# A change to a kernel

A Trainium2 kernel in Tile. Each change is traced through the code before it is run; then its result is given, and at the end why.

## The reference

~~~python
import numpy as np
import jax
import jax.numpy as jnp
def _softmax(x, axis=-1):
    return jax.nn.softmax(x, axis=axis)
def _gelu(x):
    return jax.nn.gelu(x, approximate=True)
def _silu(x):
    return jax.nn.silu(x)
def _sigmoid(x):
    return jax.nn.sigmoid(x)
def _layernorm(x, axis=-1, eps=1e-05):
    m = jnp.mean(x, axis=axis, keepdims=True)
    v = jnp.var(x, axis=axis, keepdims=True)
    return (x - m) / jnp.sqrt(v + eps)
def _scatter_add(tgt, idx, src, axis=0):
    return tgt.at[idx].add(src)
def _segment_sum(src, seg, n):
    return jax.ops.segment_sum(src, seg, n)
kernel_name = 'mk_adaln_ffn_d1_seqx_r4_e85548'
def setup_inputs(seed: int=0):
    np.random.seed(seed)
    _w = jnp.asarray
    def _rec_inputs():
        import jax
        import jax.numpy as jnp
        _rk = jax.random.key(seed)
        x = 7.971e-05 + 1 * jax.random.normal(jax.random.fold_in(_rk, 1), (16, 256, 256), jnp.float32)
        _lenS = 256 - jax.random.randint(jax.random.fold_in(_rk, 7), (16,), 0, max(1, 256 // 4) + 1, jnp.int32)
        _lenS2 = 256 - jax.random.randint(jax.random.fold_in(_rk, 8), (16,), 0, max(1, 256 // 4) + 1, jnp.int32)
        itok_B_0_6 = jax.random.randint(jax.random.fold_in(_rk, 11), (16,), 0, 7, jnp.int32)
        return (x, itok_B_0_6)
    x, itok_B_0_6 = _rec_inputs()
    def _L0_cond_setup():
        import jax, jax.numpy as jnp
        import numpy as np
        N_PROFILES = 8
        HIDDEN = 256
        BOTTLENECK = 128
        EPS = 1e-05
        key = jax.random.key(seed)
        ks = jax.random.split(key, 8)
        B, S, H, K, P = (16, 512, HIDDEN, BOTTLENECK, N_PROFILES)
        down_w = jax.random.normal(ks[0], (P, H, K), dtype=jnp.float32) * (1.0 / np.sqrt(H))
        down_b = jax.random.normal(ks[1], (P, K), dtype=jnp.float32) * 0.01
        up_w = jax.random.normal(ks[2], (P, K, H), dtype=jnp.float32) * (1.0 / np.sqrt(K))
        up_b = jax.random.normal(ks[3], (P, H), dtype=jnp.float32) * 0.01
        ln_g = jnp.ones((P, H), dtype=jnp.float32)
        ln_b = jnp.zeros((P, H), dtype=jnp.float32)
        hidden = jax.random.normal(ks[4], (B, S, H), dtype=jnp.float32)
        profile_ids = jax.random.randint(ks[5], (B,), 0, P)
        return {'hidden': hidden, 'profile_ids': profile_ids, 'down_w': down_w, 'down_b': down_b, 'up_w': up_w, 'up_b': up_b, 'ln_g': ln_g, 'ln_b': ln_b}
    _L0_cond_all = _L0_cond_setup()
    _L0_cond_in = {k: v for k, v in _L0_cond_all.items() if k in ('down_w', 'down_b', 'up_w', 'up_b', 'ln_g', 'ln_b')}
    del _L0_cond_all
    def _L0_ffn_setup():
        import jax, jax.numpy as jnp
        import numpy as np
        TOP_K = 2
        def _mlp(x, w1, b1, w2, b2):
            h = jax.nn.gelu(jnp.einsum('bsd,di->bsi', x, w1) + b1)
            return jnp.einsum('bsi,id->bsd', h, w2) + b2
        key = jax.random.key(seed)
        ks = jax.random.split(key, 8)
        B, S, D, I, E = (2, 512, 256, 1024, 8)
        s_in = 1.0 / np.sqrt(D)
        s_mid = 1.0 / np.sqrt(I)
        return {'x': jax.random.normal(ks[0], (B, S, D), jnp.float32), 'gate_w': jax.random.normal(ks[1], (D, E), jnp.float32) * s_in, 'gate_b': jnp.zeros((E,), jnp.float32), 'sh_w1': jax.random.normal(ks[2], (D, I), jnp.float32) * s_in, 'sh_b1': jnp.zeros((I,), jnp.float32), 'sh_w2': jax.random.normal(ks[3], (I, D), jnp.float32) * s_mid, 'sh_b2': jnp.zeros((D,), jnp.float32), 'ew1': jax.random.normal(ks[4], (E, D, I), jnp.float32) * s_in, 'eb1': jnp.zeros((E, I), jnp.float32), 'ew2': jax.random.normal(ks[5], (E, I, D), jnp.float32) * s_mid, 'eb2': jnp.zeros((E, D), jnp.float32)}
    _L0_ffn_all = _L0_ffn_setup()
    _L0_ffn_in = {k: v for k, v in _L0_ffn_all.items() if k in ('gate_w', 'gate_b', 'sh_w1', 'sh_b1', 'sh_w2', 'sh_b2', 'ew1', 'eb1', 'ew2', 'eb2')}
    del _L0_ffn_all
    return {'x': x, 'itok_B_0_6': itok_B_0_6, 'L0_cond_down_w': _L0_cond_in['down_w'], 'L0_cond_down_b': _L0_cond_in['down_b'], 'L0_cond_up_w': _L0_cond_in['up_w'], 'L0_cond_up_b': _L0_cond_in['up_b'], 'L0_cond_ln_g': _L0_cond_in['ln_g'], 'L0_cond_ln_b': _L0_cond_in['ln_b'], 'L0_ffn_gate_w': _L0_ffn_in['gate_w'], 'L0_ffn_gate_b': _L0_ffn_in['gate_b'], 'L0_ffn_sh_w1': _L0_ffn_in['sh_w1'], 'L0_ffn_sh_b1': _L0_ffn_in['sh_b1'], 'L0_ffn_sh_w2': _L0_ffn_in['sh_w2'], 'L0_ffn_sh_b2': _L0_ffn_in['sh_b2'], 'L0_ffn_ew1': _L0_ffn_in['ew1'], 'L0_ffn_eb1': _L0_ffn_in['eb1'], 'L0_ffn_ew2': _L0_ffn_in['ew2'], 'L0_ffn_eb2': _L0_ffn_in['eb2']}
def reference(x, itok_B_0_6, L0_cond_down_w, L0_cond_down_b, L0_cond_up_w, L0_cond_up_b, L0_cond_ln_g, L0_cond_ln_b, L0_ffn_gate_w, L0_ffn_gate_b, L0_ffn_sh_w1, L0_ffn_sh_b1, L0_ffn_sh_w2, L0_ffn_sh_b2, L0_ffn_ew1, L0_ffn_eb1, L0_ffn_ew2, L0_ffn_eb2):
    import jax
    import jax.numpy as jnp
    def _L0_cond_ref(hidden, profile_ids, down_w, down_b, up_w, up_b, ln_g, ln_b):
        import jax, jax.numpy as jnp
        import numpy as np
        N_PROFILES = 8
        HIDDEN = 256
        BOTTLENECK = 128
        EPS = 1e-05
        Wd = down_w[profile_ids]
        bd = down_b[profile_ids][:, None]
        Wu = up_w[profile_ids]
        bu = up_b[profile_ids][:, None]
        g = ln_g[profile_ids][:, None]
        b = ln_b[profile_ids][:, None]
        z = jax.nn.relu(jnp.einsum('bsh,bhk->bsk', hidden, Wd) + bd)
        y = hidden + jnp.einsum('bsk,bkh->bsh', z, Wu) + bu
        mu = jnp.mean(y, axis=-1, keepdims=True)
        var = jnp.mean(jnp.square(y - mu), axis=-1, keepdims=True)
        return (y - mu) * jax.lax.rsqrt(var + EPS) * g + b
    def _L0_ffn_ref(x, gate_w, gate_b, sh_w1, sh_b1, sh_w2, sh_b2, ew1, eb1, ew2, eb2):
        import jax, jax.numpy as jnp
        import numpy as np
        TOP_K = 2
        def _mlp(x, w1, b1, w2, b2):
            h = jax.nn.gelu(jnp.einsum('bsd,di->bsi', x, w1) + b1)
            return jnp.einsum('bsi,id->bsd', h, w2) + b2
        E = ew1.shape[0]
        router_probs = jax.nn.softmax(jnp.einsum('bsd,de->bse', x, gate_w) + gate_b, axis=-1)
        expert_values, expert_indices = jax.lax.top_k(router_probs, k=TOP_K)
        expert_values = expert_values / (jnp.sum(expert_values, axis=-1, keepdims=True) + 1e-09)
        h = jax.nn.gelu(jnp.einsum('bsd,edi->bsei', x, ew1) + eb1)
        all_outputs = jnp.einsum('bsei,eid->bsed', h, ew2) + eb2
        one_hot = jax.nn.one_hot(expert_indices, E, dtype=x.dtype)
        weights_E = (one_hot * expert_values[..., None]).sum(axis=2)
        moe_out = jnp.einsum('bse,bsed->bsd', weights_E, all_outputs)
        return x + _mlp(x, sh_w1, sh_b1, sh_w2, sh_b2) + moe_out
    x = x + _L0_ffn_ref(_L0_cond_ref(x, itok_B_0_6, L0_cond_down_w, L0_cond_down_b, L0_cond_up_w, L0_cond_up_b, L0_cond_ln_g, L0_cond_ln_b), L0_ffn_gate_w, L0_ffn_gate_b, L0_ffn_sh_w1, L0_ffn_sh_b1, L0_ffn_sh_w2, L0_ffn_sh_b2, L0_ffn_ew1, L0_ffn_eb1, L0_ffn_ew2, L0_ffn_eb2)
    return x
_drawn_inputs = setup_inputs
def setup_inputs(seed=0):
    import zlib
    import numpy as np
    out = dict(_drawn_inputs(seed))
    spreads = {'L0_cond_ln_g': (1.0, 0.2),
     'L0_cond_ln_b': (0.0, 0.1),
     'L0_ffn_gate_b': (0.0, 0.1),
     'L0_ffn_sh_b1': (0.0, 0.1),
     'L0_ffn_sh_b2': (0.0, 0.1),
     'L0_ffn_eb1': (0.0, 0.339),
     'L0_ffn_eb2': (0.0, 0.1)}
    factors = {'L0_cond_down_b': 3.595, 'L0_cond_up_b': 3.505}
    for name, (base, spread) in spreads.items():
        noise = np.random.default_rng([zlib.crc32(name.encode()), seed]).standard_normal(out[name].shape)
        drawn = base * np.exp(spread * noise) if base else spread * noise
        out[name] = jnp.asarray(drawn.astype(out[name].dtype))
    for name, factor in factors.items():
        out[name] = (out[name] * factor).astype(out[name].dtype)
    return out
~~~

## The kernel

This version passes the check below.

~~~python
from contextlib import ExitStack
import concourse.bass as bass
import concourse.tile as tile
from concourse import mybir
from concourse.bass import ds
from concourse.masks import make_identity
from concourse._compat import with_exitstack
F32 = mybir.dt.float32
F16 = mybir.dt.float16
BF16 = mybir.dt.bfloat16
I32 = mybir.dt.int32
AF = mybir.ActivationFunctionType
ALU = mybir.AluOpType
AX = mybir.AxisListType
PSUM = bass.MemoryType.PSUM
DRAM = bass.MemoryType.DRAM
P = 128
NB = 16
S = 256
D = 256
FF = 1024
E = 8
NT = NB * S
NTILE = NT // P
NC = FF // P
KC = D // P
BLK = 256
NBLK = (2 * NT + E * (BLK - 1)) // BLK
NDYN = NBLK - E
NV = E * NT + NDYN * BLK
NBUF = 3
GRPS = (4, 4, 4, 4, 4, 4, 4, 4)
G0 = tuple(sum(GRPS[:g]) for g in range(len(GRPS) + 1))
TG = 1024
P0_AT = 5
RATIO = 1.3
N_ACT = 8
N_TAB = 4
N_AHEAD = 24
ALT = (3, 5, 7)
MANUAL = ('SP',)
SCAT = 2
MID = ()
O_W1 = 0
O_W2 = 2 * KC * FF
WCOLS = O_W2 + 2 * NC * D
TAILF = 11 + D
EXP_MASK = 0x7F800000
S_BITS = float((127 + 14 + 127) << 23)
R_BITS = float(14 << 23)
LN_EPS = 1e-5
RSQRT_SEED = float(0x5F3759DF)
@with_exitstack
def adapter_moe_kernel(
    ctx: ExitStack,
    tc: tile.TileContext,
    x: bass.AP,
    xT: bass.AP,
    ids: bass.AP,
    adp: bass.AP,
    rows: bass.AP,
    lngb: bass.AP,
    gate_w: bass.AP,
    gate_b: bass.AP,
    ew: bass.AP,
    eb2: bass.AP,
    sb2: bass.AP,
    out: bass.AP,
):
    nc = tc.nc
    keep = ctx.enter_context(tc.tile_pool(name="keep", bufs=1))
    hp = ctx.enter_context(tc.tile_pool(name="hp", bufs=2))
    dp = ctx.enter_context(tc.tile_pool(name="dp", bufs=1, space=DRAM))
    ps_a = ctx.enter_context(tc.tile_pool(name="ps_a", bufs=3, space=PSUM))
    ps_y = ctx.enter_context(tc.tile_pool(name="ps_y", bufs=2, space=PSUM))
    ps_t = ctx.enter_context(tc.tile_pool(name="ps_t", bufs=3, space=PSUM))
    scr = dp.tile([E, P, WCOLS], F16, tag="scr", name="scr")
    scrt = dp.tile([E, P, TAILF], F32, tag="scrt", name="scrt")
    xrow = dp.tile([NT, 2 * D], F16, tag="xrow", name="xrow")
    idx = dp.tile([NV, 1], I32, tag="idx", name="idx")
    yrow = dp.tile([2 * NT + NV, D], F32, tag="yrow", name="yrow")
    def const(shape, dt, name):
        return keep.tile(shape, dt, tag=name, name=name)
    base = const([P, NTILE, D], F32, "base")
    xlnT = const([P, NB, 2, KC, S], F16, "xlnT")
    wsh = const([P, WCOLS], F16, "wsh")
    tsh = const([P, 11], F32, "tsh")
    L = const([P, NTILE, E], F32, "L")
    oh = const([P, 2, NTILE, E], F32, "oh")
    m1 = const([P, NTILE], F32, "m1")
    sli = const([P, 2, NTILE], I32, "sli")
    tst = [const([P, TAILF], F32, f"tst{i}") for i in range(NBUF)]
    ident = const([P, P], F16, "ident")
    make_identity(nc, ident)
    def pow2_scales(m, s_bits, r_bits):
        n = m.shape[1]
        e = hp.tile([P, n], I32, tag=f"p2e{n}", name=f"p2e{n}")
        nc.vector.tensor_scalar(m, m, 1e-18, None, ALU.max)
        nc.vector.tensor_scalar(e, m.bitcast(I32), EXP_MASK, None, ALU.bitwise_and)
        nc.vector.tensor_scalar(s_bits.bitcast(I32), e, -1.0, S_BITS, ALU.mult, ALU.add)
        nc.vector.tensor_scalar(r_bits.bitcast(I32), e, R_BITS, None, ALU.subtract)
    def allmax(dst, src):
        nc.gpsimd.partition_all_reduce(dst, src, P, bass.bass_isa.ReduceOp.max)
    ids_sb = const([1, NB], I32, "ids_sb")
    gw32 = const([P, KC, E], F32, "gw32")
    gb_t = const([P, 32], F32, "gb_t")
    sb2_b = const([P, D], F32, "sb2_b")
    gateb_b = const([P, E], F32, "gateb_b")
    amx0 = const([P, 3], F32, "amx0")
    amx = const([P, 3], F32, "amx")
    hbound = const([P, 1], F32, "hbound")
    mx = const([P, 2], F32, "mx")
    sx = const([P, 2], F32, "sx")
    rx = const([P, 2], F32, "rx")
    rlog = const([P, 1], F32, "rlog")
    gw = const([P, 2, KC, E], F16, "gw")
    def x_scales():
        nc.vector.tensor_reduce(amx0[:, 0:1], gb_t[:, 0:16], AX.X, ALU.max, apply_absolute_value=True)
        nc.vector.tensor_reduce(amx0[:, 1:2], gb_t[:, 16:32], AX.X, ALU.max, apply_absolute_value=True)
        nc.vector.tensor_reduce(amx0[:, 2:3], gw32, AX.XY, ALU.max, apply_absolute_value=True)
        allmax(amx, amx0)
        nc.vector.tensor_tensor(hbound, amx[:, 0:1], amx[:, 1:2], ALU.add)
        nc.vector.tensor_scalar(hbound, hbound, 256.0, None, ALU.mult)
        nc.vector.tensor_scalar(mx[:, 0:1], amx[:, 0:1], 16.0, amx[:, 1:2], ALU.mult, ALU.add)
        nc.vector.tensor_copy(mx[:, 1:2], amx[:, 2:3])
        pow2_scales(mx, sx, rx)
        nc.vector.tensor_tensor(rlog, rx[:, 0:1], rx[:, 1:2], ALU.mult)
        nc.vector.tensor_scalar(gw[:, 0], gw32, sx[:, 1:2], None, ALU.mult)
        nc.vector.scalar_tensor_tensor(
            gw[:, 1], gw32, sx[:, 1:2], gw[:, 0], ALU.mult, ALU.subtract
        )
    pooled = []
    def anchor(ins):
        pooled[:] = [getattr(ins, "ins", ins)]
    def rsqrt(pool, r, var, n):
        V = nc.vector
        t = pool.tile([P, n], F32, tag=f"rs_t{n}", name="rs_t")
        a = pool.tile([P, n], F32, tag=f"rs_a{n}", name="rs_a")
        V.tensor_scalar(a, var, LN_EPS, None, ALU.add)
        yield
        V.tensor_scalar(
            r.bitcast(I32), a.bitcast(I32), -0.5, RSQRT_SEED, ALU.mult, ALU.add
        )
        yield
        for _ in range(3):
            V.scalar_tensor_tensor(t, r, -0.5, r, ALU.mult, ALU.mult)
            yield
            V.tensor_tensor(t, t, a, ALU.mult)
            yield
            V.scalar_tensor_tensor(r, t, 1.5, r, ALU.add, ALU.mult)
            yield
    half = const([P, 2], F32, "half")
    nc.gpsimd.memset(half, 0.5)
    warm = const([P, 2], F32, "warm")
    def mlp_steps(xin, w, tail, evac, act_hi=False):
        hh = hp.tile([P, 2, NC, BLK], F16, tag="hh", name="hh")
        w1 = w[:, O_W1 : O_W1 + 2 * KC * FF].rearrange("p (l k f) -> p l k f", l=2, k=KC)
        w2 = w[:, O_W2 : O_W2 + 2 * NC * D].rearrange("p (l c d) -> p l c d", l=2, c=NC)
        st = {}
        def g1(c):
            if c % 4 == 0:
                st["h"] = hp.tile([P, 4, BLK], F32, tag="h32", name="h32")
            h32 = st["h"]
            pa = ps_a.tile([P, BLK], F32, tag="pa", name="pa")
            seq = [(wl, xl, k) for k in range(KC) for wl, xl in ((0, 0), (0, 1), (1, 0))]
            for i, (wl, xl, k) in enumerate(seq):
                nc.tensor.matmul(
                    pa,
                    w1[:, wl, k, c * P : (c + 1) * P],
                    xin[:, xl, k, :],
                    start=i == 0,
                    stop=i == len(seq) - 1,
                )
            nc.scalar.activation(
                h32[:, c % 4, :],
                pa,
                AF.Gelu_apprx_tanh,
                bias=tail[:, c : c + 1],
                scale=tail[:, 8:9],
            )
            if c % 4 == 3:
                hi = hh[:, 0, c - 3 : c + 1, :]
                if act_hi:
                    nc.scalar.activation(hi, h32, AF.Copy, scale=tail[:, 9:10])
                else:
                    nc.vector.tensor_scalar(hi, h32, tail[:, 9:10], None, ALU.mult)
                later.append(
                    lambda: nc.vector.scalar_tensor_tensor(
                        hh[:, 1, c - 3 : c + 1, :], h32, tail[:, 9:10], hi,
                        ALU.mult, ALU.subtract,
                    )
                )
        def g2(c):
            if c == 0:
                st["py"] = ps_y.tile([P, 2, D], F32, tag="py", name="py")
            py = st["py"]
            t = c // 4
            seq = [
                (hl, wl, k)
                for k in range((c % 4) * 2, (c % 4) * 2 + 2)
                for hl, wl in ((0, 0), (0, 1), (1, 0))
            ]
            for i, (hl, wl, k) in enumerate(seq):
                mm = nc.tensor.matmul(
                    py[:, t, :],
                    hh[:, hl, k, t * P : (t + 1) * P],
                    w2[:, wl, k, :],
                    start=c % 4 == 0 and i == 0,
                    stop=c % 4 == 3 and i == len(seq) - 1,
                )
                last_mm[:] = [getattr(mm, "ins", mm)]
            if c == 7:
                later.append(lambda: evac(py))
        return g1, g2
    pend = []
    last_mm = []
    later = []
    def settle(n):
        for f in later[:n]:
            f()
        del later[:n]
    def unit_steps(unit):
        g1, g2 = unit
        prev = pend.pop() if pend else None
        pend.append(g2)
        for c in range(NC):
            n = len(later)
            g1(c)
            settle(n)
            yield
            if prev is not None:
                n = len(later)
                prev(c)
                settle(n)
                if c == NC - 1:
                    settle(9)
                yield
    def run_unit(unit):
        for _ in unit_steps(unit):
            pass
    def flush():
        g2 = pend.pop()
        settle(9)
        for c in range(NC):
            g2(c)
        settle(9)
    def shared_unit(b, act_hi=False):
        def evac(py):
            dst = base[:, 2 * b : 2 * b + 2, :]
            nc.vector.scalar_tensor_tensor(dst, py, tsh[:, 10:11], dst, ALU.mult, ALU.add)
        return mlp_steps(xlnT[:, b], wsh, tsh, evac, act_hi)
    wst = []
    junk = [xlnT[:, NB - 2 : NB].rearrange("p b l k s -> p (b l k s)")]
    def alloc_wst(pool):
        i = len(wst)
        wst.append(pool.tile([P, WCOLS], F16, tag=f"wst{i}", name=f"wst{i}", bufs=1))
    def prep_half(e, h):
        n = 2056 - 8 * h
        if e in ALT:
            o = 2 * 1024 + h * 2 * 2056
            t = xlnT.rearrange("p b l k s -> p (b l k s)")[:, o : o + 2 * n].bitcast(F32)
        else:
            t = wp.tile([P, 2056], F32, tag="wf", name="wf", bufs=2)
        nc.sync.dma_start(t[:, 0:n], ew[e, :, h * 2056 : h * 2056 + n])
        return t
    def prep_load(e):
        return [prep_half(e, h) for h in range(2)]
    class Prep:
        def __init__(self, e, wf):
            self.e, self.wf = e, wf
            self.m0 = wp.tile([P, 3], F32, tag="m0", name="m0")
            self.m = wp.tile([P, 3], F32, tag="m", name="m")
            self.sc = wp.tile([P, 3], F32, tag="sc", name="sc")
            self.rc = wp.tile([P, 3], F32, tag="rc", name="rc")
            self.tl = wp.tile([P, 11], F32, tag="tl", name="tl")
        def square(self, h):
            o = 2 * h
            nc.scalar.activation(
                junk[0], self.wf[h][:, 0:2048], AF.Square, accum_out=self.m0[:, o : o + 1]
            )
        def bmax(self):
            nc.vector.tensor_reduce(
                self.m0[:, 1:2], self.wf[0][:, 2048:2056], AX.X, ALU.max,
                apply_absolute_value=True,
            )
        def root(self, h):
            m0, o = self.m0, 2 * h
            nc.gpsimd.tensor_tensor(m0[:, o : o + 1], m0[:, o : o + 1], half[:, 0:1], ALU.pow)
        def reduce(self, lo, hi):
            allmax(self.m[:, lo:hi], self.m0[:, lo:hi])
        def hscale(self):
            m = self.m
            nc.vector.tensor_scalar(m[:, 1:2], m[:, 0:1], hbound, m[:, 1:2], ALU.mult, ALU.add)
        def scales(self, lo, hi):
            pow2_scales(self.m[:, lo:hi], self.sc[:, lo:hi], self.rc[:, lo:hi])
        def tail1(self, tl):
            nc.vector.tensor_copy(tl[:, 0:8], self.wf[0][:, 2048:2056])
            nc.vector.tensor_tensor(tl[:, 8:9], rx[:, 0:1], self.rc[:, 0:1], ALU.mult)
            nc.vector.tensor_copy(tl[:, 9:10], self.sc[:, 1:2])
        def tail2(self, tl):
            rc = self.rc
            nc.vector.tensor_tensor(tl[:, 10:11], rc[:, 1:2], rc[:, 2:3], ALU.mult)
        def scale_steps(self):
            self.square(0)
            yield
            self.square(1)
            yield
            self.bmax()
            nc.gpsimd.tensor_tensor(
                self.m0[:, 0:3:2], self.m0[:, 0:3:2], half, ALU.pow
            )
            self.reduce(0, 3)
            yield
            self.hscale()
            self.scales(0, 3)
            self.tail1(self.tl)
            self.tail2(self.tl)
            yield
        def weights(self):
            return wsh if self.e == E else wst[self.e % NBUF]
        def hi(self, h):
            w, o = self.weights(), (O_W1, O_W2)[h]
            nc.scalar.activation(
                w[:, o : o + 2048], self.wf[h][:, 0:2048], AF.Copy,
                scale=self.sc[:, 2 * h : 2 * h + 1],
            )
        def lo(self, h):
            w, o = self.weights(), (O_W1, O_W2)[h]
            nc.vector.scalar_tensor_tensor(
                w[:, o + 2048 : o + 4096], self.wf[h][:, 0:2048],
                self.sc[:, 2 * h : 2 * h + 1], w[:, o : o + 2048], ALU.mult, ALU.subtract,
            )
        def split_steps(self):
            e, tail = self.e, tst[self.e % NBUF]
            nc.vector.tensor_copy(tail[:, 0:11], self.tl)
            nc.sync.dma_start(tail[:, 11 : 11 + D], eb2[e : e + 1, :].partition_broadcast(P))
            for h in range(2):
                self.hi(h)
                yield
                self.lo(h)
                yield
        def steps(self):
            yield from self.scale_steps()
            yield from self.split_steps()
    def run(steps):
        for _ in steps:
            pass
    def store_split(e):
        for o in (O_W1, O_W2):
            nc.sync.dma_start(scr[e, :, o : o + 4096], wst[e % NBUF][:, o : o + 4096])
        nc.sync.dma_start(scrt[e], tst[e % NBUF])
    def adapter_load(ap, b, early=None):
        xt = ap.tile([P, 2, D], F32, tag="xt", name="xt", bufs=6)
        nc.sync.dma_start(xt, x[b * S : (b + 1) * S, :].rearrange("(t p) d -> p t d", p=P))
        xTt = ap.tile([P, KC, S], F32, tag="xTt", name="xTt", bufs=4)
        nc.sync.dma_start(xTt, xT[b])
        if early is not None:
            early()
        pid = nc.sync.value_load(ids_sb[0:1, b : b + 1], min_val=0, max_val=7)
        wa = ap.tile([P, 513], F32, tag="wa", name="wa", bufs=4)
        nc.sync.dma_start(wa, adp[ds(pid, 1)].rearrange("o p f -> (o p) f"))
        rw = ap.tile([P, 3, D], F32, tag="rw", name="rw", bufs=6)
        nc.sync.dma_start(
            rw.rearrange("p r d -> p (r d)"), rows[ds(pid, 1), :].partition_broadcast(P)
        )
        return xt, xTt, wa, rw
    def adapter_x(ap, loaded):
        y, xTt, wa, rw = loaded
        anchor(nc.gpsimd.tensor_tensor(y, y, rw[:, 0:1, :].broadcast_to([P, 2, D]), ALU.add))
        return y, xTt, wa, rw
    def adapter_z(ap, loaded):
        y, xTt, wa, rw = loaded
        pz = ps_t.tile([P, S], F32, tag="pt", name="pz")
        for k in range(KC):
            nc.tensor.matmul(
                pz, wa[:, k * P : (k + 1) * P], xTt[:, k, :], start=k == 0, stop=k == KC - 1
            )
        zT = ap.tile([P, S], F32, tag="zT", name="zT")
        return zT, lambda: nc.scalar.activation(zT, pz, AF.Relu, bias=wa[:, 512:513])
    def adapter_up(loaded, zT):
        wa = loaded[2]
        py = ps_t.tile([P, 2, D], F32, tag="pt", name="pya")
        for t in range(2):
            nc.tensor.matmul(
                py[:, t, :], zT[:, t * P : (t + 1) * P], wa[:, 256:512], start=True, stop=True
            )
        return py
    def adapter_stats(ap, loads, pys):
        n = len(loads)
        st = ap.tile([P, 2 * n, 6], F32, tag=f"st{n}", name="st")
        mv = ap.tile([P, 2 * n, 2], F32, tag=f"mv{n}", name="mv")
        rstd = ap.tile([P, 2 * n], F32, tag=f"rstd{n}", name="rstd")
        for i in range(n):
            y = loads[i][0]
            nc.vector.tensor_tensor(y, pys[i], y, ALU.add)
            yield 600
            for t in range(2):
                nc.vector.bn_stats(st[:, 2 * i + t, :], y[:, t, :])
                yield 335
        for j in range(2 * n):
            nc.vector.bn_aggr(mv[:, j, :], st[:, j, :])
            yield
        yield from rsqrt(ap, rstd, mv[:, :, 1], 2 * n)
        for i in range(n):
            y, xTt, wa, rw = loads[i]
            yield (rw, y, mv[:, 2 * i : 2 * i + 2, :], rstd[:, 2 * i : 2 * i + 2])
    def adapter_ln(b, st):
        rw, y, mv, rstd = st
        xn = base[:, 2 * b : 2 * b + 2, :]
        for t in range(2):
            nc.vector.scalar_tensor_tensor(
                y[:, t, :], y[:, t, :], mv[:, t, 0:1], rw[:, 1, :], ALU.subtract, ALU.mult
            )
            yield 396
        for t in range(2):
            nc.vector.scalar_tensor_tensor(
                xn[:, t, :], y[:, t, :], rstd[:, t : t + 1], rw[:, 2, :], ALU.mult, ALU.add
            )
            yield 396
    def adapter_hi(ap, b):
        hl = ap.tile([P, 2, 2, D], F16, tag="hl", name="hl")
        xn = base[:, 2 * b : 2 * b + 2, :]
        nc.scalar.activation(hl[:, :, 0, :], xn, AF.Copy, scale=sx[:, 0:1])
        return hl
    def adapter_lo(b, hl):
        xn = base[:, 2 * b : 2 * b + 2, :]
        ins = nc.vector.scalar_tensor_tensor(
            hl[:, :, 1, :], xn, sx[:, 0:1], hl[:, :, 0, :], ALU.mult, ALU.subtract
        )
        nc.sync.dma_start(
            xrow[b * S : (b + 1) * S, :].rearrange("(t p) f -> p t f", p=P),
            hl.rearrange("p t l d -> p t (l d)"),
        )
        return getattr(ins, "ins", ins)
    def adapter_T(b, hl):
        pt = ps_t.tile([P, 2, KC, S], F16, tag="pt", name="ptx")
        for t in range(2):
            for l in range(2):
                for k in range(KC):
                    nc.tensor.transpose(
                        pt[:, l, k, t * P : (t + 1) * P],
                        hl[:, t, l, k * P : (k + 1) * P],
                        ident,
                    )
        return lambda: nc.scalar.activation(xlnT[:, b], pt, AF.Copy)
    def gate(b):
        pg = ps_t.tile([P, 2, E], F32, tag="pt", name="pg")
        for t in range(2):
            tok = slice(t * P, (t + 1) * P)
            seq = [(xl, wl, k) for k in range(KC) for xl, wl in ((0, 0), (0, 1), (1, 0))]
            for i, (xl, wl, k) in enumerate(seq):
                nc.tensor.matmul(
                    pg[:, t, :], xlnT[:, b, xl, k, tok], gw[:, wl, k, :],
                    start=i == 0, stop=i == len(seq) - 1,
                )
        return lambda: nc.vector.scalar_tensor_tensor(
            L[:, 2 * b : 2 * b + 2, :], pg, rlog,
            gateb_b.unsqueeze(1).broadcast_to([P, 2, E]), ALU.mult, ALU.add,
        )
    def iota_f(n, name, base=0, step=1, cm=0, dt=F32):
        ti = const([P, n], I32, name + "_i")
        nc.gpsimd.iota(ti, pattern=[[step, n]], base=base, channel_multiplier=cm)
        if dt is I32:
            return ti
        tf = const([P, n], dt, name)
        nc.vector.tensor_copy(tf, ti)
        return tf
    rev8 = iota_f(E, "rev8", base=E, step=-1)
    vbase = iota_f(E, "vbase", step=NT)
    iota128 = iota_f(P, "iota128", dt=F16)
    iota_p = iota_f(1, "iota_p", cm=1)
    tokid = iota_f(2 * NTILE, "tokid", step=P, cm=1, dt=I32)
    ltri = const([P, P], F16, "ltri")
    nc.vector.tensor_scalar(ltri, iota128, iota_p, None, ALU.is_gt)
    ones = const([P, P], F16, "ones")
    nc.vector.memset(ones, 1.0)
    mc = const([P, len(GRPS) + 1, E], F16, "mc")
    nc.vector.memset(mc[:, 0, :], 0.0)
    def route_top(rp, g):
        V = nc.vector
        j0, GRP = G0[g], GRPS[g]
        TJ = [P, GRP, E]
        js = slice(j0, j0 + GRP)
        rev_b = rev8.unsqueeze(1).broadcast_to(TJ)
        def rt(shape, dt, name):
            return rp.tile(shape, dt, tag=name, name=name)
        def first_max(src, m, o):
            i = rt([P, GRP], F32, "imax")
            t = rt(TJ, F32, "fm")
            V.tensor_reduce(m, src, AX.X, ALU.max)
            yield
            V.tensor_tensor(t, src, m.unsqueeze(2).broadcast_to(TJ), ALU.is_ge)
            yield
            V.tensor_tensor(t, t, rev_b, ALU.mult)
            yield
            V.tensor_reduce(i, t, AX.X, ALU.max)
            yield
            V.tensor_tensor(o, rev_b, i.unsqueeze(2).broadcast_to(TJ), ALU.is_equal)
            yield
        Lg = L[:, js, :]
        yield from first_max(Lg, m1[:, js], oh[:, 0, js, :])
        L2 = rt(TJ, F32, "L2")
        V.scalar_tensor_tensor(L2, oh[:, 0, js, :], -3.0e38, Lg, ALU.mult, ALU.add)
        yield
        m2 = rt([P, GRP], F32, "m2")
        yield from first_max(L2, m2, oh[:, 1, js, :])
        M = rt(TJ, F16, "M")
        V.tensor_tensor(M, oh[:, 0, js, :], oh[:, 1, js, :], ALU.add)
        yield
        ms = rt([P, E], F32, "ms")
        V.tensor_reduce(ms, M.rearrange("p j e -> p e j"), AX.X, ALU.add)
        yield
        V.tensor_tensor(mc[:, g + 1, :], mc[:, g, :], ms, ALU.add)
        yield
        yield M
    def route(rp, g):
        for v in route_top(rp, g):
            if v is not None:
                M = v
            yield None
        yield from route_slots(rp, g, M)
    def route_slots(rp, g, M):
        V = nc.vector
        j0, GRP = G0[g], GRPS[g]
        TJ = [P, GRP, E]
        js = slice(j0, j0 + GRP)
        def rt(shape, dt, name):
            return rp.tile(shape, dt, tag=name, name=name)
        pr = ps_t.tile(TJ, F32, tag="pt", name="pr")
        nc.tensor.matmul(pr, ltri, M, start=True, stop=False)
        for j in range(GRP - 1):
            n = GRP - 1 - j
            nc.tensor.matmul(
                pr[:, j + 1 :, :], ones, M[:, j : j + 1, :].broadcast_to([P, n, E]),
                start=False, stop=False,
            )
        nc.tensor.matmul(
            pr, ones, mc[:, g : g + 1, :].broadcast_to(TJ), start=False, stop=True
        )
        slot = rt(TJ, F32, "slot")
        V.tensor_tensor(slot, pr, vbase.unsqueeze(1).broadcast_to(TJ), ALU.add)
        yield
        t2 = rt([P, 2, GRP, E], F32, "t2")
        V.tensor_tensor(
            t2, oh[:, :, js, :], slot.unsqueeze(1).broadcast_to([P, 2, GRP, E]), ALU.mult
        )
        yield
        sl = rt([P, 2, GRP], F32, "sl")
        V.tensor_reduce(sl, t2, AX.X, ALU.add)
        yield
        V.tensor_copy(sli[:, :, js], sl)
        yield
        todo.extend((c, j) for j in range(j0, j0 + GRP) for c in range(2))
    todo = []
    def scatter_ids(n):
        for _ in range(min(n, len(todo))):
            c, j = todo.pop(0)
            with tc.issue_after(pooled[0]):
                ins = nc.gpsimd.indirect_dma_start(
                    out=idx[:, :],
                    out_offset=bass.IndirectOffsetOnAxis(ap=sli[:, c, j : j + 1], axis=0),
                    in_=tokid[:, c * NTILE + j : c * NTILE + j + 1],
                    in_offset=None,
                )
            apart("isc", ins)
    def apart(group, ins):
        ins = getattr(ins, "ins", ins)
        tc.declare_no_dep(ins, group=group, reason="rows of the scatters differ")
        tc.add_to_no_dep_group(group, ins)
    meta = const([P, 2, NDYN], I32, "meta")
    itab = const([P, 2, NBLK], I32, "itab")
    gtab = const([P, 2, NBLK], I32, "gtab")
    NTH = NT // BLK
    thr = iota_f(NTH, "thr", step=BLK)
    io8 = iota_f(E, "io8")
    ios = iota_f(NDYN, "ios")
    q1 = const([P, 1], F32, "q1")
    nc.vector.tensor_scalar(q1, iota_p, float(E), None, ALU.subtract)
    isdyn = const([P, 1], F32, "isdyn")
    nc.vector.tensor_scalar(isdyn, iota_p, float(E), None, ALU.is_ge)
    stat_row = const([P, 1], F32, "stat_row")
    nc.vector.tensor_scalar(stat_row, iota_p, float(E), float(NTH), ALU.is_lt, ALU.mult)
    nc.vector.tensor_tensor(stat_row, stat_row, iota_p, ALU.mult)
    vrow = const([P, E], F32, "vrow")
    nc.vector.tensor_scalar(vrow, vbase, 1.0 / BLK, 1.0, ALU.mult, ALU.add)
    ident32 = const([P, P], F32, "ident32")
    nc.vector.tensor_copy(ident32, ident)
    counted = []
    def block_table(rp, ahead):
        V = nc.vector
        def rt(shape, dt, name):
            return rp.tile(shape, dt, tag=name, name=name)
        pc = ps_t.tile([P, E], F32, tag="pt", name="pc")
        mm = nc.tensor.matmul(pc, ones, mc[:, len(GRPS), :], start=True, stop=True)
        counted.append(getattr(mm, "ins", mm))
        cnt = rt([P, E], F32, "cnt")
        V.tensor_copy(cnt, pc)
        c1 = rt([P, E, NTH], F32, "c1")
        V.tensor_tensor(
            c1,
            cnt.unsqueeze(2).broadcast_to([P, E, NTH]),
            thr.unsqueeze(1).broadcast_to([P, E, NTH]),
            ALU.is_gt,
        )
        nb = rt([P, E], F32, "nb")
        V.tensor_reduce(nb, c1[:, :, 1:], AX.X, ALU.add)
        ea = rt([P, E], F32, "ea")
        eb = rt([P, E], F32, "eb")
        V.tensor_copy(ea, nb)
        ends, dst = ea, eb
        for sh in (1, 2, 4):
            V.tensor_copy(dst[:, 0:sh], ends[:, 0:sh])
            V.tensor_tensor(dst[:, sh:], ends[:, sh:], ends[:, : E - sh], ALU.add)
            ends, dst = dst, ends
        off = rt([P, E], F32, "off")
        V.tensor_tensor(off, nb, ends, ALU.subtract)
        V.tensor_tensor(off, off, vrow, ALU.add)
        ce = rt([P, E], F32, "ce")
        ebp = rt([P, 1], F32, "ebp")
        row = rt([P, 1], F32, "row")
        inv = rt([P, 1], F32, "inv")
        rowi = rt([P, 1], I32, "rowi")
        V.tensor_scalar(ce, ends, q1, None, ALU.is_le)
        V.tensor_reduce(ebp, ce, AX.X, ALU.add)
        V.scalar_tensor_tensor(ce, io8, ebp, off, ALU.is_equal, ALU.mult)
        V.tensor_reduce(row, ce, AX.X, ALU.add)
        V.tensor_scalar(inv, ebp, float(E), float(E * NTH), ALU.is_equal, ALU.mult)
        V.tensor_tensor(row, row, inv, ALU.add)
        V.tensor_scalar(row, row, q1, isdyn, ALU.add, ALU.mult)
        V.tensor_scalar(row, row, stat_row, float(NV // BLK - 1), ALU.add, ALU.min)
        V.tensor_copy(rowi, row)
        itT = rt([P, BLK], I32, "itT")
        nc.gpsimd.indirect_dma_start(
            out=itT[:, :],
            out_offset=None,
            in_=idx.rearrange("(r c) o -> r (c o)", c=BLK),
            in_offset=bass.IndirectOffsetOnAxis(ap=rowi[:, 0:1], axis=0),
        )
        itf = rt([P, BLK], F32, "itf")
        V.tensor_copy(itf, itT)
        with tc.issue_after(counted[0]):
            ahead()
        pi = ps_t.tile([P, 2, P], F32, tag="pt", name="pi")
        with tc.issue_after(last_mm[0]):
            for t in range(2):
                nc.tensor.transpose(pi[:, t, :], itf[:, t * P : (t + 1) * P], ident32)
        V.tensor_copy(itab, pi[:, :, 0:NBLK])
        V.tensor_scalar(gtab, itab, NT - 1, None, ALU.bitwise_and)
        TD = [P, NDYN, E]
        c2 = rt(TD, F32, "c2")
        V.tensor_tensor(
            c2,
            ends.unsqueeze(1).broadcast_to(TD),
            ios.unsqueeze(2).broadcast_to(TD),
            ALU.is_le,
        )
        ext = rt([P, NBUF + NDYN], F32, "ext")
        V.tensor_copy(ext[:, 0:NBUF], io8[:, E - NBUF : E])
        V.tensor_reduce(ext[:, NBUF:], c2, AX.X, ALU.add)
        V.tensor_scalar(ext[:, NBUF:], ext[:, NBUF:], float(E - 1), None, ALU.min)
        chg = rt([P, NDYN], F32, "chg")
        V.tensor_tensor(chg, ext[:, NBUF:], ext[:, 0:NDYN], ALU.not_equal)
        V.tensor_copy(meta[:, 0, :], ext[:, NBUF:])
        V.tensor_copy(meta[:, 1, :], chg)
    w1t = const([P, NTILE], F32, "w1t")
    w2t = const([P, NTILE], F32, "w2t")
    def top2_weights(rp):
        V = nc.vector
        T8 = [P, NTILE, E]
        def rt(shape, name):
            return rp.tile(shape, F32, tag=name, name=name, bufs=1)
        tmp = rt(T8, "tmp")
        ex = rt(T8, "ex")
        V.tensor_tensor(tmp, L, m1.unsqueeze(2).broadcast_to(T8), ALU.subtract)
        nc.scalar.activation(ex, tmp, AF.Exp)
        rs = rt([P, NTILE], "rs")
        V.tensor_reduce(rs, ex, AX.X, ALU.add)
        V.reciprocal(rs, rs)
        pv = rt([P, 2, NTILE], "pv")
        for c in range(2):
            V.tensor_tensor(tmp, ex, oh[:, c], ALU.mult)
            V.tensor_reduce(pv[:, c, :], tmp, AX.X, ALU.add)
            V.tensor_tensor(pv[:, c, :], pv[:, c, :], rs, ALU.mult)
        den = rt([P, NTILE], "den")
        V.tensor_tensor(den, pv[:, 0, :], pv[:, 1, :], ALU.add)
        V.tensor_scalar(den, den, 1e-9, None, ALU.add)
        V.reciprocal(den, den)
        V.tensor_tensor(w1t, pv[:, 0, :], den, ALU.mult)
        V.tensor_tensor(w2t, pv[:, 1, :], den, ALU.mult)
    alloc_wst(keep)
    wp = ctx.enter_context(tc.tile_pool(name="wp", bufs=2))
    with tc.tile_pool(name="ap", bufs=2) as ap, tc.tile_pool(name="rp", bufs=1) as rp:
        fill = xlnT[:, NB - 3].rearrange("p l k s -> p (l k s)").bitcast(I32)[:, 0 : NV // P]
        nc.gpsimd.iota(fill, pattern=[[1, NV // P]], base=2 * NT, channel_multiplier=NV // P)
        def shared_steps():
            for b in range(NB):
                for _ in unit_steps(shared_unit(b, act_hi=b < N_ACT)):
                    yield False
                yield True
        fillers = shared_steps()
        clock = {"pe": 0.0, "dve": 0.0}
        delayed = []
        def at(k, f):
            delayed.append([k, f])
            return delayed[-1]
        def force(d):
            if d in delayed:
                delayed.remove(d)
                d[1]()
        def substep():
            next(fillers)
            clock["pe"] += 650
            clock["dve"] += 190
            scatter_ids(SCAT)
            for d in list(delayed):
                d[0] -= 1
                if d[0] <= 0:
                    delayed.remove(d)
                    d[1]()
        def dve(ns):
            clock["dve"] += ns
            while clock["pe"] < clock["dve"] * RATIO:
                substep()
        def pe(ns, k=0):
            clock["pe"] += ns
            for _ in range(k):
                substep()
        def merge(*gens):
            res = [[] for _ in gens]
            live = list(range(len(gens)))
            while live:
                for g in list(live):
                    v = next(gens[g], "end")
                    if v == "end":
                        live.remove(g)
                    elif v is None or isinstance(v, int):
                        dve(v or 75)
                    else:
                        res[g].append(v)
            return res
        def chain(*gens):
            for g in gens:
                yield from g
        def call(f, ns=75):
            f()
            yield ns
        def whole_unit():
            while not next(fillers, True):
                pass
        ET = mybir.EngineType
        ALLE = {ET.SP, ET.PE, ET.DVE, ET.Activation}
        ld, hl, ys = {}, {}, {}
        with tc.manual_schedule(engines=ALLE | {ET.Pool}):
            nc.scalar.activation(warm, half, AF.Gelu_apprx_tanh)
            nc.sync.dma_start(ids_sb, ids)
            def first():
                nc.sync.dma_start(gb_t, lngb)
                nc.sync.dma_start(gw32, gate_w)
            ld[0] = adapter_load(ap, 0, first)
            wf = [prep_half(E, 0)]
            ld[1] = adapter_load(ap, 1)
            wf.append(prep_half(E, 1))
            nc.sync.dma_start(gateb_b, gate_b.partition_broadcast(P))
            nc.sync.dma_start(idx.rearrange("(p c) o -> p (c o)", p=P), fill)
            ld[2] = adapter_load(ap, 2)
            ld[3] = adapter_load(ap, 3)
            x_scales()
            def up(b):
                z, f = adapter_z(ap, ld[b])
                f()
                return adapter_up(ld[b], z)
            def now(gen):
                return [v for v in gen if not (v is None or isinstance(v, int))]
            adapter_x(ap, ld[0])
            py = up(0)
            ps = Prep(E, wf)
            ps.square(0)
            (ys[0],) = now(adapter_stats(ap, [ld[0]], [py]))
            ps.bmax()
            ps.root(0)
            ps.reduce(0, 2)
            now(adapter_ln(0, ys.pop(0)))
            hl[0] = adapter_hi(ap, 0)
            py = up(1)
            ps.square(1)
            ps.hscale()
            ps.scales(0, 2)
            adapter_lo(0, hl[0])
            adapter_x(ap, ld[1])
            ps.root(1)
            ps.reduce(2, 3)
            ps.hi(0)
            adapter_T(0, hl[0])()
            ps.tail1(tsh)
            ps.lo(0)
            ps.scales(2, 3)
            ps.tail2(tsh)
            (ys[1],) = now(adapter_stats(ap, [ld[1]], [py]))
            ps.hi(1)
            now(adapter_ln(1, ys.pop(1)))
            hl[1] = adapter_hi(ap, 1)
            ps.lo(1)
            started = adapter_lo(1, hl[1])
            adapter_x(ap, ld[2])
            adapter_x(ap, ld[3])
        with tc.manual_schedule(engines={ET.SP}):
            NP = NB // 2
            lev, pys, preps = [], [], None
            def rest(n):
                for _ in range(n):
                    yield 0
            def ups(bs, n):
                yield from rest(n)
                zs = []
                for b in bs:
                    z, f = adapter_z(ap, ld[b])
                    pe(1708)
                    zs.append((b, z, at(2, f)))
                    yield 0
                yield from rest(3)
                for b, z, d in zs:
                    force(d)
                    pys.append(adapter_up(ld[b], z))
                    pe(1708)
                    yield 0
            def norm(bs, n):
                yield from rest(n)
                for i, b in enumerate(bs):
                    for j, ns in enumerate(adapter_ln(b, ys[b])):
                        yield ns
                        if i and j == 1:
                            hl[bs[0]] = adapter_hi(ap, bs[0])
                adapter_lo(bs[0], hl[bs[0]])
                yield 663
                hl[bs[1]] = adapter_hi(ap, bs[1])
                yield from rest(3)
                adapter_lo(bs[1], hl[bs[1]])
                yield 663
            def prep_calls():
                for _ in range(3):
                    yield from rest(4)
                    next(preps, None)
                    yield 0
            def step(p):
                nonlocal lev, pys, preps
                if p + 1 < NP:
                    for b in (2 * p + 2, 2 * p + 3):
                        ld[b] = adapter_load(ap, b)
                        adapter_x(ap, ld[b])
                if p == P0_AT:
                    preps = Prep(0, prep_load(0)).steps()
                if p == 1:
                    at(1, adapter_T(1, hl[1]))
                    pe(856, 1)
                for f in lev:
                    f()
                lev = []
                segs = []
                if p < NP:
                    segs.append(None)
                if 4 * (p - 1) in G0[1:] and p - 2 < NP:
                    g = G0.index(4 * (p - 1)) - 1
                    segs.append(route(rp, g))
                if 1 < p and p - 1 < NP:
                    segs.append(norm((2 * p - 2, 2 * p - 1), 7 if p < NP else 0))
                if p + 1 < NP:
                    segs.append(ups((2 * p + 2, 2 * p + 3), 9))
                if preps is not None:
                    segs.append(prep_calls())
                old = pys
                pys = []
                if p < NP:
                    segs[0] = adapter_stats(ap, [ld[2 * p], ld[2 * p + 1]], old)
                res = merge(*segs)
                if p < NP:
                    ys[2 * p], ys[2 * p + 1] = res[0]
                if p - 1 < NP:
                    ds_ = []
                    if p > 1:
                        for b in (2 * p - 2, 2 * p - 1):
                            ds_.append(at(1, adapter_T(b, hl[b])))
                            pe(856, 1)
                    pe(0, 1)
                    for d in ds_:
                        force(d)
                    for b in (2 * p - 2, 2 * p - 1):
                        lev.append(gate(b))
                        pe(300)
                if preps is not None:
                    next(preps, None)
            with tc.issue_after(started):
                merge(ups((2, 3), 0))
                step(1)
            for p in range(2, NP + 3):
                step(p)
            while delayed:
                substep()
            print("A used", clock)
            if preps is not None:
                run(preps)
            scatter_ids(99)
            nc.sync.dma_start(sb2_b, sb2.partition_broadcast(P))
            def ahead():
                for _ in range(N_AHEAD):
                    next(fillers)
            block_table(rp, ahead)
        with tc.issue_after(counted[0]):
            for _ in range(N_TAB):
                whole_unit()
    junk[0] = xlnT[:, 0:2].rearrange("p b l k s -> p (b l k s)")
    cp = ctx.enter_context(tc.tile_pool(name="cp", bufs=3))
    alloc_wst(cp)
    alloc_wst(cp)
    last_gather = []
    def block_gather(s):
        xg = cp.tile([P, 2, 2 * D], F16, tag="xg", name="xg", bufs=4)
        for t in range(2):
            ins = nc.gpsimd.indirect_dma_start(
                out=xg[:, t, :],
                out_offset=None,
                in_=xrow[:, :],
                in_offset=bass.IndirectOffsetOnAxis(ap=gtab[:, t, s : s + 1], axis=0),
            )
        last_gather[:] = [getattr(ins, "ins", ins)]
        return xg
    def block_weights(s):
        q = s - E
        e = nc.sync.value_load(meta[0:1, 0, q : q + 1], min_val=0, max_val=E - 1)
        chg = nc.sync.value_load(meta[0:1, 1, q : q + 1], min_val=0, max_val=1)
        kw = dict(cond=chg, cond_hint=False)
        src = scr[ds(e, 1)].rearrange("o p f -> (o p) f")
        w = wst[s % NBUF]
        nc.sync.dma_start(tst[s % NBUF], scrt[ds(e, 1)].rearrange("o p f -> (o p) f"), **kw)
        for lo in (O_W1, O_W2):
            nc.sync.dma_start(w[:, lo : lo + 4096], src[:, lo : lo + 4096], **kw)
    def block_T(xg):
        pt = ps_t.tile([P, 2, KC, BLK], F16, tag="pt", name="ptg")
        for t in range(2):
            for l in range(2):
                for k in range(KC):
                    o = l * D + k * P
                    nc.tensor.transpose(
                        pt[:, l, k, t * P : (t + 1) * P], xg[:, t, o : o + P], ident
                    )
        xgT = cp.tile([P, 2, KC, BLK], F16, tag="xgT", name="xgT", bufs=2)
        nc.vector.tensor_copy(xgT, pt)
        return xgT
    def block_unit(s, xgT):
        tail = tst[s % NBUF]
        def evac(py):
            ysb = cp.tile([P, 2, D], F32, tag="ysb", name="ysb", bufs=2)
            nc.vector.scalar_tensor_tensor(
                ysb, py, tail[:, 10:11],
                tail[:, 11 : 11 + D].unsqueeze(1).broadcast_to([P, 2, D]),
                ALU.mult, ALU.add,
            )
            for t in range(2):
                ins = nc.gpsimd.indirect_dma_start(
                    out=yrow[:, :],
                    out_offset=bass.IndirectOffsetOnAxis(ap=itab[:, t, s : s + 1], axis=0),
                    in_=ysb[:, t, :],
                    in_offset=None,
                )
                apart("ysc", ins)
        return mlp_steps(xgT, wst[s % NBUF], tail, evac)
    def combine_load(g):
        yl = wst[g % NBUF].bitcast(F32).rearrange("p (c j d) -> p c j d", c=2, d=D)
        for c in range(2):
            r0 = c * NT + g * TG
            nc.sync.dma_start(
                yl[:, c], yrow[r0 : r0 + TG, :].rearrange("(j p) d -> p j d", p=P)
            )
        return yl
    def combine(b, yl):
        for t in range(2):
            j = 2 * b + t
            for c, w in ((0, w1t), (1, w2t)):
                nc.vector.scalar_tensor_tensor(
                    base[:, j, :], yl[:, c, j % (TG // P), :], w[:, j : j + 1], base[:, j, :],
                    ALU.mult, ALU.add,
                )
        nc.sync.dma_start(
            out[b * S : (b + 1) * S, :].rearrange("(t p) d -> p t d", p=P),
            base[:, 2 * b : 2 * b + 2, :],
        )
    def add_x(b):
        xr = cp.tile([P, 2, D], F32, tag="xr", name="xr", bufs=2)
        nc.sync.dma_start(xr, x[b * S : (b + 1) * S, :].rearrange("(t p) d -> p t d", p=P))
        bb = base[:, 2 * b : 2 * b + 2, :]
        nc.gpsimd.tensor_tensor(bb, bb, xr, ALU.add)
        nc.gpsimd.tensor_tensor(bb, bb, sb2_b.unsqueeze(1).broadcast_to([P, 2, D]), ALU.add)
    with tc.manual_schedule(engines={ET.SP}):
        xg = {s: block_gather(s) for s in range(3)}
        run(Prep(1, prep_load(1)).steps())
        nxt = Prep(2, prep_load(2))
        store_split(0)
        store_split(1)
        run(nxt.scale_steps())
        xgT = {0: block_T(xg.pop(0))}
        for s in range(NBLK):
            if s + 3 < NBLK:
                xg[s + 3] = block_gather(s + 3)
            for n, _ in enumerate(unit_steps(block_unit(s, xgT.pop(s)))):
                if n == 6 and s + 1 < NBLK:
                    xgT[s + 1] = block_T(xg.pop(s + 1))
            e = s + 2
            if e < E:
                if e + 1 < E:
                    wf = prep_load(e + 1)
                run(nxt.split_steps())
                store_split(e)
                if e + 1 < E:
                    nxt = Prep(e + 1, wf)
                    run(nxt.scale_steps())
            elif e < NBLK:
                block_weights(e)
            if s in MID:
                whole_unit()
            if s == 12:
                top2_weights(cp)
            if s > 12 and s - 13 < NB:
                with tc.issue_after(last_gather[0]):
                    add_x(s - 13)
        with tc.issue_after(last_mm[0]):
            for _ in fillers:
                pass
            flush()
            yl = {g: combine_load(g) for g in range(NBUF)}
            for b in range(NB):
                g = b * S // TG
                if b * S % TG == 0 and g not in yl:
                    yl[g] = combine_load(g)
                combine(b, yl[g])
def _layout(i):
    import numpy as np
    a = {k: np.asarray(v) for k, v in i.items()}
    x = a["x"]
    pre, ffn = "L0_cond_", "L0_ffn_"
    wd = a[pre + "down_w"].reshape(8, KC, P, P).transpose(0, 2, 1, 3).reshape(8, P, KC * P)
    adp = np.concatenate([wd, a[pre + "up_w"], a[pre + "down_b"][:, :, None]], axis=2)
    rows = np.concatenate([a[pre + "up_b"], a[pre + "ln_g"], a[pre + "ln_b"]], axis=1)
    lngb = np.concatenate(
        [a[pre + "ln_g"].reshape(P, 16), a[pre + "ln_b"].reshape(P, 16)], axis=1
    )
    w1 = np.concatenate([a[ffn + "ew1"], a[ffn + "sh_w1"][None]])
    w2 = np.concatenate([a[ffn + "ew2"], a[ffn + "sh_w2"][None]])
    b1 = np.concatenate([a[ffn + "eb1"], a[ffn + "sh_b1"][None]])
    n = E + 1
    ew = np.concatenate(
        [
            w1.reshape(n, KC, P, FF).transpose(0, 2, 1, 3).reshape(n, P, KC * FF),
            b1.reshape(n, NC, P).transpose(0, 2, 1),
            w2.reshape(n, NC, P, D).transpose(0, 2, 1, 3).reshape(n, P, NC * D),
        ],
        axis=2,
    )
    return {
        "x": x.reshape(NT, D),
        "xT": x.reshape(NB, S, KC, P).transpose(0, 3, 2, 1),
        "ids": a["itok_B_0_6"].reshape(1, NB),
        "adp": adp,
        "rows": rows,
        "lngb": lngb,
        "gate_w": a[ffn + "gate_w"].reshape(KC, P, E).transpose(1, 0, 2),
        "gate_b": a[ffn + "gate_b"].reshape(1, E),
        "ew": ew,
        "eb2": a[ffn + "eb2"],
        "sb2": a[ffn + "sh_b2"].reshape(1, D),
    }
def kernel(**inputs):
    import numpy as _np
    import concourse.bacc as _bacc
    import concourse.tile as _tile
    from concourse import mybir as _mybir
    from concourse.bass_utils import run_bass_kernel_spmd as _run
    nc = _bacc.Bacc("TRN2", target_bir_lowering=False, num_devices=1)
    arrays, args = {}, []
    for name, a in _layout(inputs).items():
        a = _np.ascontiguousarray(a)
        arrays[f"in_{name}_dram"] = a
        args.append(
            nc.dram_tensor(
                f"in_{name}_dram", a.shape, _mybir.dt.from_np(a.dtype), kind="ExternalInput"
            ).ap()
        )
    args.append(nc.dram_tensor("out_0_dram", (NT, D), F32, kind="ExternalOutput").ap())
    with _tile.TileContext(nc) as tc:
        adapter_moe_kernel(tc, *args)
    r = _run(nc, [arrays], core_ids=[0])
    return r.results[0]["out_0_dram"].reshape(NB, S, D)
~~~

## The check

Each version is built for the chip and then run in the instruction-level simulator with its race detector on. The run must end, and the outputs must be finite and agree with the reference within bounds. A version can fail by a data race, a semaphore race, a deadlock, NaN or inf, wrong values, a read of memory that it has not written, or a refusal by the build. The simulator fills memory that was never written with NaN and refuses most reads of bytes that still belong to an earlier tile. Tile gives a tile its slot at its first write; tiles of one tag take their slots in the order in which the code first writes them, while other ready work may be reordered; a deadlock over slots is found when the kernel is built.

## Change 1, to the kernel above

~~~diff
--- before.py
+++ after.py
@@ -35,8 +35,8 @@
 P0_AT = 5
 RATIO = 1.3
 N_ACT = 8
-N_TAB = 4
-N_AHEAD = 24
+N_TAB = 2
+N_AHEAD = 16
 ALT = (3, 5, 7)
 MANUAL = ('SP',)
 SCAT = 2
~~~

### Trace

1. One hunk, two constants. `N_TAB` 4 to 2 alters `for _ in range(N_TAB): whole_unit()`. `N_AHEAD` 24 to 16 alters `ahead()` in `block_table`. Both set how far `fillers` advances before the block phase. The shared units read `xlnT[:, b]` and `wsh`, update `base`, and use tags pa, py, hh, h32.

2. Yields per unit. Unit 0 has no `prev`: 8 False plus one True, 9 yields. Later units give 16 False plus True, 17. The total is 9 + 15·17 = 264. With `MID = ()`, whatever remains runs at `for _ in fillers: pass`, after the block loop. The change takes 8 yields and two whole units off the early part.

3. What overwrites `xlnT` in the block phase? `junk[0] = xlnT[:, 0:2]` covers batches 0 and 1. For e in `ALT`, `o = 2 * 1024 + h * 2 * 2056`, in f16 elements, 1024 per batch. h=0 covers 2048..6159. h=1 has o = 6160, n = 2048, and covers 6160..10255. Batch 9 is 9216..10239, and batch 10 begins at 10240. So batches 2 to 9 and the first 16 elements of batch 10 receive fp32 weight bytes. The first such write is `prep_load(3)` at s = 0. Units 0 to 10 must have their g1 steps written before it. A later unit reads `xin[:, xl, k, :]` after the DMA in program order, and Tile orders it so, without a race.

4. Yield index needed. Unit b ≥ 1 starts after 9 + 17(b−1) yields; unit 10 starts at 162, and its last g1 is yield 162 + 15 = 177. Let A be the substeps of the adapter phase. After `ahead` the position is A + N_AHEAD. Each `whole_unit` ends on a True, at positions 9, 26, ..., 179 (unit 10), 196, 213. The new code needs the second True after A + 16 to be at least 179, so A + 16 ≥ 145, A ≥ 129. The old code needed A + 24 ≥ 111, A ≥ 87, so its passing decides nothing here.

5. Estimate of A from the clocks. Each substep adds 650 to pe and 190 to dve. The condition pe ≥ 1.3·dve gains 650 − 247 = 403 per substep. An int 0 yield counts `v or 75`, 75.
- `adapter_stats`, n = 2: 1200 + 1340 + 4·75 + 11·75 = 3665.
- `norm`: 7·75 + 8·396 + 663 + 225 + 663 = 5244; 4719 at p = 8.
- `ups` with 9: (9 + 2 + 3 + 2)·75 = 1200, pe 6832. The first `ups((2, 3), 0)`: 525, pe 6832.
- `route`: 14 yields, the M yield, 4 slot yields: 19·75 = 1425.
- `prep_calls`: 15·75 = 1125 for p ≥ 5.
- Transposes and gates: pe 1712 + 600, with three forced substeps.

6. Running balance, pe − 1.3·dve, by step.
- Opening `ups`: +6150, 0 substeps. The initial rests are absent and pe comes first.
- p = 1: +856 + 403; dve 4865 costs 6325; pe +6832; no deficit; tail +403 + 600. Balance about 8900, A = 2.
- p = 2: route g=0 (4 ∈ G0): dve 11534 costs 14994, pe +6832. Balance about 740, then tail 1712 + 1209 + 600: about 4260. A = 5.
- p = 3: 4260 + 6832 − 14994 = −3900, about 10 substeps, plus 3. A = 18, balance about 3500.
- p = 4: −4640, 12 + 3. A = 33.
- p = 5, 6: prep adds 1463: 15 + 3 each. A = 69.
- p = 7: no ups; dve 11459 costs 14897; −11380, 28 + 3. A = 100.
- p = 8: route, norm, prep: 7269 costs 9450; −5930, 15 + 3. A = 118.
- p = 9: route g=7 (32 ∈ G0, 7 < 8), prep: 2550 costs 3315, covered by the balance of 3500.
- p = 10: prep costs 1463; about 3. A ≈ 121.
Mid-step overshoot could add a few substeps, but surplus carries forward; at p = 2 pe arrives at round 10 with balance still positive.

7. Cross-check. Final dve without substeps: 525 + 4865 + 3·11534 + 2·12659 + 11459 + 7269 + 2550 + 1125 = 87713, ×1.3 = 114027. Fixed pe: 7·6832 + 856 + 7·1712 + 8·600 = 65464. (114027 − 65464)/403 = 120.5, so A = 121.

8. Positions. Old: 121 + 24 = 145, the True of unit 8 already consumed; four units end at 213, unit 12. New: 137; the Trues are 145 and 162, so unit 9 is the last done. Unit 10 runs at the end, after `prep_load(7)` has written `xlnT[:, 10, 0, 0, 0:16]`.

9. What those bytes are. Eight fp32 weights of expert 7's w2 per partition, read as 16 f16 on 128 partitions. The low halves are random mantissa bits; exponent 11111 has probability 1/32, so about 32 of 1024 are NaN or inf. These are moving operands for tokens 0..15 of batch 10, and the contraction over partitions carries them into `pa`, `h32`, `py` and `base`. The bytes belong to the same tile, so no ownership refusal arises.

10. Remaining places. `add_x` and the late evac are both additions to `base`, ordered through the tile. `wsh` and `tsh` are never rewritten. Batches 11 to 15 lie beyond element 10255. Two extra late units reuse the same tags as the three that already ran there, each slot freed by readers written before it.

11. Forecast. The clobbered start of batch 10 is read on every schedule, given A = 121 < 129. NaN should reach the matmul results and the output rows of batch 10.

Verdict before the run: it produces NaN or inf (chance of passing: 6 in 100).

### Result

The version produced NaN or inf.

~~~text
NonfiniteError: xlnT_78 has 18 nan elements, 0.054931640625%
~~~

## Trying a fix

Steps 3, 8 and 9 found this. The percentage makes 18 NaNs out of 32768 elements, one `xin[:, xl, k, :]` operand of 128 by 256. So few fit the 16 overwritten columns of batch 10. Unit 10 needs one more `whole_unit()` before `prep_load(3)`.

~~~diff
--- before.py
+++ after.py
@@ -36,5 +36,5 @@
 RATIO = 1.3
 N_ACT = 8
-N_TAB = 2
+N_TAB = 3
 N_AHEAD = 16
 ALT = (3, 5, 7)
~~~

A wholly overwritten batch 9 would show hundreds of NaNs, so unit 9 had likely finished. The third `whole_unit()` then ends at position 179 or later, past unit 10's last g1 at 177. Batches 11 to 15 lie beyond the overwritten bytes. `N_AHEAD = 16` stays, and `N_TAB` stays below 4. No tile is added. The remaining risk is a different hidden ordering or slot fault, which looks small because late units already ran there. Chance of passing: 93 in 100.

The patched version passed the check.

The run confirms that one more `whole_unit()` puts unit 10 ahead of the weight staging; the patched version was not run on a chip. It cures the fault by program order. It gives up one of the three whole units that the change had postponed. The overlap of `prep_half` with batch 10 stays, so the order still depends on the substep count; by the trace's estimate nine substeps are spare.

## Why change 1 failed

The rule comes from the code: `prep_half` stages weights for e in `ALT` inside `xlnT`, in elements 2048 to 10255, so every shared unit from 2 to 10 must read its batch before `prep_load(3)` at s = 0. Units 0 and 1 must be read earlier still, before `junk[0]` receives the squares of `Prep(1)`. Before the change, by the trace's estimate of A, 24 steps in `ahead` and four whole units carried the fillers to unit 12. The overlap was there already. The code settles that a chip would read the same weight bytes as activations for 16 tokens (not run).

The trace in hindsight. Steps 3, 4 and 8 decided it. The failing run needs A below 129 and the patched run, which must end unit 10 in three whole units, needs A of at least 112. The estimate of 121 in steps 6 and 7 lies between; no run printed A itself.

Step 10 is false in "Two extra late units". With the change, units 10 to 15 run late against 13 to 15 before, by the trace's own positions in step 8, so three are extra; in the patched version two are.

Step 9's "about 32 of 1024" assumed uniform mantissa bits; the message counts 18 NaN. Step 11 expected NaN in results and output rows, while the message names the operand `xlnT_78`. The runs showed no second fault.

To carry over. When constants that pace a generator of deferred work are lowered, count which units are written before their input tile is reused as scratch. Compare that count with the exact last element the scratch view covers, including a partial overlap into the next slice.
